# A change to a kernel

A Trainium2 kernel in raw Bass for eight cores. Each change is traced through the code before it is run; then its result is given, and at the end why.

## The inputs

From the reference program:

~~~python
kernel_name = 'mk_sandwich_d1_jaxref_2048_acc702'
def setup_inputs(seed: int = 0):
    np.random.seed(seed)
    _w = jnp.asarray
    def _L0_attn_setup():
        import jax, jax.numpy as jnp
        import numpy as np
        B, L, C, K = (4, 1024, 32, 64)
        key = jax.random.key(seed)
        k1, k2, k3, k4, k5 = jax.random.split(key, 5)
        scale = 1.0 / np.sqrt(K)
        return {'x': jax.random.normal(k1, (B, L, C * K), dtype=jnp.float32), 'Wqkv': jax.random.normal(k2, (C, K, 3 * K), dtype=jnp.float32) * scale, 'bqkv': jax.random.normal(k3, (C, 3 * K), dtype=jnp.float32) * 0.02, 'Wout': jax.random.normal(k4, (K, K), dtype=jnp.float32) * scale, 'bout': jax.random.normal(k5, (K,), dtype=jnp.float32) * 0.02}
    _L0_attn_in = _L0_attn_setup()
    def _L0_ffn_setup():
        import jax, jax.numpy as jnp
        import numpy as np
        DIM_IN = 2048
        DIM_HIDDEN = 8192
        key = jax.random.key(seed)
        k_x, k_g, k_u, k_d = jax.random.split(key, 4)
        s_in = 1.0 / np.sqrt(DIM_IN)
        s_hid = 1.0 / np.sqrt(DIM_HIDDEN)
        x = jax.random.normal(k_x, (4, 2048, DIM_IN), dtype=jnp.float32)
        w_gate = jax.random.uniform(k_g, (DIM_HIDDEN, DIM_IN), jnp.float32, -s_in, s_in)
        w_up = jax.random.uniform(k_u, (DIM_HIDDEN, DIM_IN), jnp.float32, -s_in, s_in)
        w_down = jax.random.uniform(k_d, (DIM_IN, DIM_HIDDEN), jnp.float32, -s_hid, s_hid)
        return {'x': x, 'w_gate': w_gate, 'w_up': w_up, 'w_down': w_down}
    _L0_ffn_in = _L0_ffn_setup()
    _d = {
        "L0_attn_x": _L0_attn_in["x"],
        "L0_attn_Wqkv": _L0_attn_in["Wqkv"],
        "L0_attn_bqkv": _L0_attn_in["bqkv"],
        "L0_attn_Wout": _L0_attn_in["Wout"],
        "L0_attn_bout": _L0_attn_in["bout"],
        "L0_ffn_w_gate": _L0_ffn_in["w_gate"],
        "L0_ffn_w_up": _L0_ffn_in["w_up"],
        "L0_ffn_w_down": _L0_ffn_in["w_down"],
    }
    _x0 = _d["L0_attn_x"]
    _d["L0_attn_x"] = jax.random.normal(jax.random.fold_in(jax.random.key(seed), 1), (4, 4096, 2048), dtype=_x0.dtype)
    del _x0
    return _d
~~~

## The kernel

This version passes the check below. Parts that the changes do not touch are left out, as marked.

~~~python
import numpy as np
import concourse.bass as bass
import concourse.mybir as mybir
from concourse.bass_utils import run_bass_kernel_spmd
F32 = mybir.dt.float32
BF16 = mybir.dt.bfloat16
AF = mybir.ActivationFunctionType
ALU = mybir.AluOpType
NCORES = 8
D = 2048
HID = 8192
TOK = 2048
T = 128
NC = TOK // T
W = 512
NW = TOK // W
# ... lines 17 to 23 stand in the diff
NR = 4
NCAST = 8
def atoms(g):
    s = g - FFN0
    if s < 0 or s >= 64 * NW:
        return []
    w, r = divmod(s, 64)
    return [(w, a) for a in range(3 * r // 2, 3 * (r + 1) // 2)]
def piece(a):
    if a < 32:
        return "gu", 0, a
    if a < 48:
        return "down", 0, a - 32
    if a < 80:
        return "gu", 1, a - 16
    return "down", 1, a - 80
def build_program():
    nc = bass.Bass("TRN2", target_bir_lowering=False)
    xH = nc.dram_tensor("xH", [TOK, D], F32, kind="ExternalInput").ap()
# ... lines 43 to 52 left out
    x2h = nc.dram_tensor("x2h", [TOK, D], BF16, kind="Internal").ap()
    xnh = nc.dram_tensor("xnh", [TOK, D], BF16, kind="Internal").ap()
    yT = nc.dram_tensor("yT", [D, TOK], F32, kind="ExternalOutput").ap()
    yv = yT.rearrange("(fp p) tok -> p fp tok", p=128)
    A_ = nc.alloc_sbuf_tensor
# ... lines 58 to 68 left out
    xb_sb = [A_(f"xb_sb{i}", [128, NFT * T], BF16) for i in range(NX)]
    sq_sb = A_("sq_sb", [128, NFT * T], BF16)
    xn1_sb = A_("xn1_sb", [128, NFT * T], BF16)
    es_sb = A_("es_sb", [128, NE * 4096], BF16)
    q_sb = [A_(f"q_sb{i}", [128, 16 * T], BF16) for i in range(2)]
    k_sb = [A_(f"k_sb{i}", [128, 32 * T], BF16) for i in range(2)]
    v_sb = [A_(f"v_sb{i}", [128, 16 * T], BF16) for i in range(2)]
# ... lines 76 to 79 left out
    ao_sb = A_("ao_sb", [128, NFT * T], BF16)
    a_sb = {n: A_(f"a_sb{n}", [128, T], BF16) for n in (1, 2, 3)}
    b_sb = {n: A_(f"b_sb{n}", [128, T], BF16) for n in (1, 2, 3)}
    mean_sb = A_("mean_sb", [128, T], F32)
    msq_sb = A_("msq_sb", [128, T], F32)
    var_sb = A_("var_sb", [128, T], F32)
    xn2_sb = A_("xn2_sb", [128, 4 * NFT * T], BF16)
    gated_sb = A_("gated_sb", [128, 32 * W], BF16)
    y2_sb = A_("y2_sb", [128, NFT * W], BF16)
    e1_sb = A_("e1_sb", [128, W], F32)
    m_sb = [A_(f"m_sb{i}", [128, W], BF16) for i in range(2)]
    sqw_sb = [A_(f"sqw_sb{i}", [128, W], BF16) for i in range(2)]
    x2s_sb = [A_(f"x2s_sb{i}", [128, W], BF16) for i in range(2)]
    outs_sb = A_("outs_sb", [128, W], F32)
    a4_sb = A_("a4_sb", [128, W], BF16)
    b4_sb = A_("b4_sb", [128, W], BF16)
    mean4_sb = A_("mean4_sb", [128, W], F32)
    P_ = nc.alloc_psum_tensor
    fps = [P_(f"fps{i}", [128, 512], F32) for i in range(4)]
    acc = [P_(f"acc{i}", [128, 512], F32) for i in range(2)]
    mps = [P_(f"mps{i}", [128, 512], F32) for i in range(2)]
    xn2v = xn2_sb.ap().rearrange("p (c f t) -> p c f t", c=4, f=NFT)
    aov = ao_sb.ap().rearrange("p (f t) -> p f t", f=NFT)
    def es(n):
        return es_sb.ap()[:, (n % NE) * 4096:(n % NE + 1) * 4096]
    S_ = nc.alloc_semaphore
    d_wq, d_wout, d_bias = S_("d_wq"), S_("d_wout"), S_("d_bias")
# ... lines 107 to 115 stand in the diff
    d_end = [S_(f"d_end{i}") for i in range(8)]
    p_st = {n: S_(f"p_st{n}") for n in (1, 2, 3)}
    p_qkv, p_acc, p_tile, p_st4 = S_("p_qkv"), S_("p_acc"), S_("p_tile"), S_("p_st4")
    a_sq = {n: S_(f"a_sq{n}") for n in (1, 2, 3)}
    a_rs = {n: S_(f"a_rs{n}") for n in (1, 2, 3)}
    a_qkv, a_ao, a_exp, a_rz = S_("a_qkv"), S_("a_ao"), S_("a_exp"), S_("a_rz")
    a_sig, a_y2, a_sq4, a_rs4 = S_("a_sig"), S_("a_y2"), S_("a_sq4"), S_("a_rs4")
    v_init = S_("v_init")
# ... lines 124 to 132 stand in the diff
        o = 2 * 4096 + 1024 * (dt % 8)
# ... lines 134 to 143 stand in the diff
                tensor.matmul(out=mps[bank].ap()[:, 0:T], lhsT=ones_sb.ap(),
                              rhs=src.ap()[:, ft * T:(ft + 1) * T],
                              start=(ft == 0), stop=(ft == NFT - 1), skip_group_check=True)
            tensor.wait_ge(a_sq[k], c + 1)
            for ft in range(NFT):
                mm = tensor.matmul(out=mps[bank].ap()[:, T:2 * T], lhsT=ones_sb.ap(),
                                   rhs=sq_sb.ap()[:, ft * T:(ft + 1) * T],
                                   start=(ft == 0), stop=(ft == NFT - 1), skip_group_check=True)
            mm.then_inc(p_st[k], 1)
        def in_stats(c):
            tensor.wait_ge(d_x[c % NX], x_count(c))
            if c == 0:
                tensor.wait_ge(v_init, 1)
            else:
                tensor.wait_ge(a_qkv, 8 * c)
            stats(1, c, xb_sb[c % NX], 0)
        def out_stats(c):
            tensor.wait_ge(a_ao, 4 * c + 4)
# ... lines 162 to 187 stand in the diff
                        cp, r0, r1, blk = 4 * u + i, 64 * b, 64 * b + 64, 16
                    else:
                        cp, r0, r1 = 8 * (u % 2) + 4 * b + i, 0, 128
                        blk = 0 if u < 6 else 32
                    mm = tensor.matmul(
                        out=mps[b].ap()[:, i * T:(i + 1) * T],
                        lhsT=wq_sb.ap()[r0:r1, (blk + cp) * 128:(blk + cp + 1) * 128],
                        rhs=xn1_sb.ap()[r0:r1, cp * T:(cp + 1) * T],
                        start=True, stop=True)
            mm.then_inc(p_qkv, 1)
        def accumulate(n):
            half, jj = n // 8, n % 8
            tensor.wait_ge(v_p, n + 1)
            if jj == 0:
                if n == 0:
                    tensor.wait_ge(d_wout, 16)
                else:
                    tensor.wait_ge(a_ao, 2 * half)
            pv = es(n).rearrange("p (j m s t) -> p j s m t", j=2, m=16, s=2)
# ... lines 207 to 210 left out
                            out=acc[mh].ap()[64 * par:64 * par + 64, :],
                            lhsT=wout_sb.ap()[:, 64 * par:64 * par + 64],
                            rhs=pv[:, j, par, 8 * mh:8 * mh + 8, :],
                            start=(jj == 0 and j == 0), stop=(jj == 7 and j == 1),
                            tile_position=(0, 64 * par), skip_group_check=True)
            mm.then_inc(p_acc, 1)
        def stats4(w, dt):
            tensor.wait_ge(v_y2, 16 * w + dt + 1)
            tensor.matmul(out=fps[2].ap(), lhsT=ones_sb.ap(),
                          rhs=y2_sb.ap()[:, dt * W:(dt + 1) * W],
                          start=(dt == 0), stop=(dt == NFT - 1))
            tensor.wait_ge(a_sq4, 16 * w + dt + 1)
            tensor.matmul(out=fps[3].ap(), lhsT=ones_sb.ap(), rhs=sqw_sb[dt % 2].ap(),
                          start=(dt == 0), stop=(dt == NFT - 1)).then_inc(p_st4, 1)
        def gate_up(w, a, h):
            n = 64 * w + h
            fb = 2 * (h % 2)
            for i in range(2):
                t = 192 * w + 2 * a + i
# ... lines 230 to 237 stand in the diff
                    tensor.wait_ge(v_gated, n - 1)
                if h == 32:
                    tensor.wait_ge(a_y2, 16 * w + 15 + i)
                elif h == 0 and w > 0:
                    tensor.wait_ge(v_y2, 16 * (w - 1) + 15 + i)
                elif h == 1 and w > 0:
                    tensor.wait_ge(v_ln4, 4 * (w - 1) + 3)
                for ft in range(NFT):
                    mm = tensor.matmul(out=fps[fb + i].ap(),
                                       lhsT=ring_sb[t % NR].ap()[:, ft * 128:(ft + 1) * 128],
                                       rhs=xn2v[:, :, ft, :],
                                       start=(ft == 0), stop=(ft == NFT - 1))
                mm.then_inc(p_tile, 1)
        def down(w, a, hh, dt):
            for i in range(2):
                t = 192 * w + 2 * a + i
                tensor.wait_ge(d_ring[t % NR], 16 * (t // NR + 1))
                if i == 0:
                    if dt == 0:
                        tensor.wait_ge(v_gated, 64 * w + 32 * hh + 31)
                    elif dt >= 2 and hh == 0:
                        tensor.wait_ge(a_y2, 16 * w + dt - 1)
                    elif dt >= 2:
                        tensor.wait_ge(v_y2, 16 * w + dt - 1)
                for sh in range(16):
# ... lines 263 to 265 left out
                    mm = tensor.matmul(out=fps[dt % 2].ap(),
                                       lhsT=ring_sb[t % NR].ap()[:, sh * 128:(sh + 1) * 128],
                                       rhs=gated_sb.ap()[:, ht * W:(ht + 1) * W],
                                       start=(ht == 0), stop=(ht == 31))
                mm.then_inc(p_tile, 1)
# ... lines 271 to 273 left out
            kind, hh, i = piece(a)
            if kind == "gu":
                gate_up(w, a, i)
                if i == 0 and w > 0:
                    stats4(w - 1, 14)
                    stats4(w - 1, 15)
            else:
                down(w, a, hh, i)
        in_stats(0)
        for u in range(8):
            qkv(0, u)
        for g in range(NSTEP):
            c, k = divmod(g, 16)
            if 2 <= g < NOP + 2:
                accumulate(g - 2)
            at = atoms(g)
            if at:
                ffn(*at[0])
# ... lines 292 to 305 stand in the diff
        stats4(NW - 1, 14)
        stats4(NW - 1, 15)
    def dve_program(vector):
        vector.memset(ones_sb.ap(), 1.0).then_inc(v_init, 1)
        vector.memset(cst_sb.ap()[:, 0:1], EPS)
        vector.memset(cst_sb.ap()[:, 1:2], 1.0).then_inc(v_init, 1)
        def norm_math(k, c):
            sem, n0, bank = v_ln[k], 4 * c, 1 if k == 3 else 0
            vector.wait_ge(p_st[k], c + 1)
            vector.tensor_scalar_mul(out=mean_sb.ap(), in0=mps[bank].ap()[:, 0:T],
                                     scalar1=1.0 / D).then_inc(sem, 1)
            vector.wait_ge(sem, n0 + 1)
            vector.tensor_mul(out=msq_sb.ap(), in0=mean_sb.ap(), in1=mean_sb.ap()).then_inc(sem, 1)
            vector.wait_ge(sem, n0 + 2)
            vector.scalar_tensor_tensor(out=var_sb.ap(), in0=mps[bank].ap()[:, T:2 * T],
                                        scalar=1.0 / D, in1=msq_sb.ap(), op0=ALU.mult,
# ... lines 322 to 335 stand in the diff
            q = q_sb[c % 2].ap().rearrange("p (j t) -> p j t", j=16)[:, 2 * jj:2 * jj + 2, ts]
            k = k_sb[c % 2].ap().rearrange("p (e t) -> p e t", e=32)[:, :, ts]
            s = es(n).rearrange("p (j e t) -> p j e t", j=2, e=32)
            if n % 16 == 0:
                vector.wait_ge(a_qkv, 8 * c + 6)
            if n >= NE:
                vector.wait_ge(p_acc, n - NE + 1)
            vector.tensor_tensor(out=s, in0=q.unsqueeze(2).broadcast_to([128, 2, 32, 64]),
                                 in1=k.unsqueeze(1).broadcast_to([128, 2, 32, 64]),
                                 op=ALU.mult).then_inc(v_s, 1)
        def row_sums(n):
            e = es(n).rearrange("p (j x) -> p j x", j=2)
            z = zs_sb.ap().rearrange("p (j x) -> p j x", j=2)
            vector.wait_ge(a_exp, n + 1)
            vector.tensor_add(out=z, in0=e[:, :, 0:1024], in1=e[:, :, 1024:2048]).then_inc(v_z, 1)
            for i, ww in enumerate((512, 256, 128)):
                vector.wait_ge(v_z, 5 * n + 1 + i)
                vector.tensor_add(out=z[:, :, 0:ww], in0=z[:, :, 0:ww],
# ... lines 354 to 359 left out
        def weigh(n):
# ... lines 361 to 366 left out
            if n % 16 == 0:
                vector.wait_ge(a_qkv, 8 * c + 8)
# ... lines 369 to 374 left out
            vector.tensor_tensor(out=p, in0=p,
                                 in1=u.unsqueeze(2).broadcast_to([128, 2, 32, 64]),
                                 op=ALU.mult).then_inc(v_p, 1)
        def gated(w, h):
# ... lines 379 to 383 left out
            vector.wait_ge(p_tile, 192 * w + 2 * (h + 16 * (h // 32)) + 2)
            vector.wait_ge(v_t1, n + 1)
            if h == 32:
                vector.wait_ge(p_tile, 192 * w + 96)
            elif h == 0 and w > 0:
                vector.wait_ge(p_tile, 192 * w)
            vector.tensor_mul(out=gated_sb.ap()[:, hs * W:(hs + 1) * W],
                              in0=m_sb[pb].ap(), in1=fps[fb + 1].ap()).then_inc(v_gated, 1)
        def add_half(w, dt):
            y = y2_sb.ap()[:, dt * W:(dt + 1) * W]
            vector.wait_ge(p_tile, 192 * w + 160 + 2 * dt + 2)
            if dt == 0:
                vector.wait_ge(a_y2, 16 * w + 16)
            vector.tensor_add(out=y, in0=y, in1=fps[dt % 2].ap()).then_inc(v_y2, 1)
        def out_math(w):
            n0 = 4 * w
            vector.wait_ge(p_st4, 16 * w + 16)
            vector.tensor_scalar_mul(out=mean4_sb.ap(), in0=fps[2].ap(),
                                     scalar1=1.0 / D).then_inc(v_ln4, 1)
            vector.wait_ge(v_ln4, n0 + 1)
            vector.tensor_mul(out=e1_sb.ap(), in0=mean4_sb.ap(),
                              in1=mean4_sb.ap()).then_inc(v_ln4, 1)
            vector.wait_ge(v_ln4, n0 + 2)
            vector.scalar_tensor_tensor(out=e1_sb.ap(), in0=fps[3].ap(), scalar=1.0 / D,
                                        in1=e1_sb.ap(), op0=ALU.mult,
# ... lines 409 to 433 stand in the diff
                gated(w, i)
                if i == 0 and w > 0:
                    out_math(w - 1)
                elif i == 1 and w > 0:
                    out_shift(w - 1)
            elif hh == 1:
# ... lines 440 to 445 stand in the diff
            if k == 1 and c + 1 < NC:
# ... lines 447 to 454 stand in the diff
            if late:
                ffn(*late[0])
            if g < NOP:
                row_sums(g)
            if 1 <= g <= NOP:
                weigh(g - 1)
# ... lines 461 to 478 stand in the diff
            scalar.activation(out=sq_sb.ap(), in_=src.ap(), func=AF.Square).then_inc(a_sq[k], 1)
        def in_squares(c):
# ... lines 481 to 510 stand in the diff
            scalar.wait_ge(p_qkv, 8 * c + u + 1)
            if c == 0 and u == 0:
                scalar.wait_ge(d_bias, 64)
            if c >= 2:
                if u == 0:
                    scalar.wait_ge(v_s, 16 * (c - 1))
                elif u == 6:
                    scalar.wait_ge(v_u, 16 * (c - 1))
            for b in range(2):
                for i in range(4):
                    if u < 4:
                        e = 2 * (4 * u + i) + b
                        dst, bias, col = k_sb[c % 2], bk_sb, e
                    else:
                        cp = 8 * (u % 2) + 4 * b + i
                        dst, bias, col = (q_sb[c % 2], bq_sb, cp) if u < 6 else (v_sb[c % 2], bv_sb, cp)
                    op = scalar.activation(out=dst.ap()[:, col * T:(col + 1) * T],
                                           in_=mps[b].ap()[:, i * T:(i + 1) * T],
                                           func=AF.Identity, bias=bias.ap()[:, col:col + 1])
            op.then_inc(a_qkv, 1)
# ... lines 531 to 537 stand in the diff
                    in_=acc[mh].ap().rearrange("p (m t) -> p m t", m=8), func=AF.Identity,
                    bias=bo_sb.ap()[:, 0:1]).then_inc(a_ao, 1)
        def exps(n):
            scalar.wait_ge(v_s, n + 1)
            scalar.activation(out=es(n), in_=es(n), func=AF.Exp, scale=0.125).then_inc(a_exp, 1)
        def inv_z(n):
            scalar.wait_ge(v_z, 5 * n + 5)
            if n >= 2:
                scalar.wait_ge(v_u, n - 1)
            scalar.activation(out=rz_sb[n % 2].ap(), in_=zf_sb[n % 2].ap(),
                              func=AF.Ln).then_inc(a_rz, 1)
            scalar.wait_ge(a_rz, 2 * n + 1)
            scalar.activation(out=rz_sb[n % 2].ap(), in_=rz_sb[n % 2].ap(), func=AF.Exp,
                              scale=-1.0).then_inc(a_rz, 1)
        def sigmoid(w, h):
            n, pb, fb = 64 * w + h, h % 2, 2 * (h % 2)
            scalar.wait_ge(p_tile, 192 * w + 2 * (h + 16 * (h // 32)) + 1)
            if n >= 1:
                scalar.wait_ge(a_sig, 3 * n)
            if h == 1 and w > 0:
                scalar.wait_ge(a_rs4, 2 * w)
            scalar.activation(out=e1_sb.ap(), in_=fps[fb].ap(), func=AF.Exp,
                              scale=-1.0).then_inc(a_sig, 1)
            scalar.wait_ge(a_sig, 3 * n + 1)
            scalar.activation(out=e1_sb.ap(), in_=e1_sb.ap(), func=AF.Ln,
                              bias=1.0).then_inc(a_sig, 1)
            scalar.wait_ge(a_sig, 3 * n + 2)
            if n >= 2:
                scalar.wait_ge(v_gated, n - 1)
            scalar.activation(out=m_sb[pb].ap(), in_=e1_sb.ap(), func=AF.Exp,
                              scale=-1.0).then_inc(a_sig, 1)
# ... lines 569 to 575 stand in the diff
            scalar.wait_ge(v_y2, 16 * w + dt + 1)
            if 16 * w + dt >= 2:
                scalar.wait_ge(p_st4, 16 * w + dt - 1)
            scalar.activation(out=sqw_sb[dt % 2].ap(), in_=y2_sb.ap()[:, dt * W:(dt + 1) * W],
                              func=AF.Square).then_inc(a_sq4, 1)
        def rstd4(w):
            scalar.wait_ge(v_ln4, 4 * w + 3)
            scalar.activation(out=e1_sb.ap(), in_=e1_sb.ap(), func=AF.Ln,
# ... lines 584 to 590 stand in the diff
            kind, hh, i = piece(a)
            if kind == "gu":
                if i == 0 and w > 0:
                    out_squares4(w - 1, 15)
                sigmoid(w, i)
                if i == 0 and w > 0:
                    rstd4(w - 1)
            elif hh == 0:
                keep_half(w, i)
            elif i >= 1:
                out_squares4(w, i - 1)
        in_squares(0)
        rstd(1, 0)
        for u in range(8):
            qkv(0, u)
        exps(0)
        for g in range(NSTEP):
            c, k = divmod(g, 16)
            if k == 0 and c + 1 < NC:
                in_squares(c + 1)
            elif k == 1 and c + 1 < NC:
                rstd(1, c + 1)
            if 1 <= c <= NC:
                if k == 2:
# ... lines 615 to 626 stand in the diff
            if g < NOP:
                inv_z(g)
            if k == 1 and 1 <= c <= NC:
                attn_out(c - 1, 1)
# ... lines 631 to 639 stand in the diff
        out_squares4(NW - 1, 15)
        rstd4(NW - 1)
# ... lines 642 to 648 stand in the diff
            kind, hh, i = piece(t // 2)
            if kind == "gu":
                src = (wgT if t % 2 == 0 else wuT)[i * 128:(i + 1) * 128, :]
            else:
                r0 = ((2 * hh + t % 2) * 16 + i) * 128
                src = wdT[r0:r0 + 128, :]
            if t >= NCAST:
# ... lines 656 to 776 stand in the diff
            sync.dma_start(out=sb.ap(), in_=dr).then_inc(d_bias, 16)
        def tile(t):
            i = t % 192
            if t < 192:
                sync.wait_ge(d_cast[t % NCAST], 16 * (t // NCAST + 1))
            if t >= NR:
                sync.wait_ge(p_tile, t - NR + 1)
            sync.dma_start(out=ring_sb[t % NR].ap(),
# ... lines 785 to 818 stand in the diff
            sync.wait_ge(d_end[i], 32)
    with nc.Block() as block:
        @block.tensor
        def _(tensor):
            pe_program(tensor)
        @block.vector
        def _(vector):
            dve_program(vector)
        @block.scalar
        def _(scalar):
            act_program(scalar)
        @block.gpsimd
        def _(gpsimd):
            pool_program(gpsimd)
        @block.sync
        def _(sync):
            sp_program(sync)
    return nc
_PROG = [None]
def _host_inputs(L0_attn_x, L0_attn_Wqkv, L0_attn_bqkv, L0_attn_Wout,
# ... lines 839 to 873 left out
    bq = np.ascontiguousarray(np.concatenate(
        [qpart[0::2].T, qpart[1::2].T], axis=0))
    bv = np.ascontiguousarray(np.concatenate(
        [vpart[0::2].T, vpart[1::2].T], axis=0))
    bk = np.ascontiguousarray(np.concatenate([kpart.T, kpart.T], axis=0))
# ... lines 879 to 881 left out
    for i in range(NCORES):
        xs = xt[i * TOK:(i + 1) * TOK]
        xHc = np.ascontiguousarray(
            xs.reshape(NC, T, NFT, 128).transpose(0, 3, 2, 1)
# ... lines 886 to 893 left out
def kernel(L0_attn_x, L0_attn_Wqkv, L0_attn_bqkv, L0_attn_Wout, L0_attn_bout,
# ... lines 895 to 901 left out
    parts = [np.asarray(r["yT"]).T for r in res.results]
    out = np.concatenate(parts, axis=0).reshape(4, 4096, D)
    return np.ascontiguousarray(out, dtype=np.float32)
~~~

## The check

Each version is built for the chip and then run in the instruction-level simulator with its race detector on. The run must end, and the outputs must be finite and agree with the reference within bounds. A version can fail by a data race, a semaphore race, a deadlock, NaN or inf, wrong values, a read of memory that it has not written, or a refusal by the build. The simulator fills memory that was never written with NaN and refuses most reads of bytes that still belong to an earlier tile.

## Change 1, to the kernel above

~~~diff
--- before.py
+++ after.py
@@ -17,7 +17,7 @@
 NFT = D // 128
 EPS = 1e-5
 NOP = 256
-FFN0 = 75
+FFN0 = 70
 NSTEP = FFN0 + 64 * NW
 NE = 4
 NX = 4
@@ -107,9 +107,9 @@
     d_x = [S_(f"d_x{i}") for i in range(NX)]
     d_cast = [S_(f"d_cast{i}") for i in range(NCAST)]
     d_ring = [S_(f"d_ring{i}") for i in range(NR)]
-    d_spill = S_("d_spill")
-    d_stage = [S_(f"d_stage{i}") for i in range(4)]
-    d_xn2 = [S_(f"d_xn2{i}") for i in range(4)]
+    d_spill = [S_(f"d_spill{i}") for i in range(NX)]
+    d_stage = [S_(f"d_stage{i}") for i in range(3)]
+    d_xn2 = [S_(f"d_xn2{i}") for i in range(3)]
     d_res = [S_(f"d_res{i}") for i in range(2)]
     d_out = S_("d_out")
     d_last = [S_(f"d_last{i}") for i in range(4)]
@@ -124,9 +124,8 @@
     v_ln = {n: S_(f"v_ln{n}") for n in (1, 2, 3)}
     v_s, v_z, v_u, v_p = S_("v_s"), S_("v_z"), S_("v_u"), S_("v_p")
     v_t1, v_gated, v_y2, v_ln4 = S_("v_t1"), S_("v_gated"), S_("v_y2"), S_("v_ln4")
-    v_fin = S_("v_fin")
-    g_xn1, g_x2, g_xn2, g_fin = S_("g_xn1"), S_("g_x2"), S_("g_xn2"), S_("g_fin")
-    g_end = S_("g_end")
+    v_xn1, v_x2, v_xn2 = S_("v_xn1"), S_("v_x2"), S_("v_xn2")
+    v_fin, v_end = S_("v_fin"), S_("v_end")
     def x_count(c):
         return 16 * (c // NX + 1)
     def end_slot(dt):
@@ -134,10 +133,8 @@
         return es_sb.ap()[:, o:o + 1024].bitcast(F32)
     def end_x2(dt):
         return es_sb.ap()[:, 0:2 * 4096].rearrange("p (c f t) -> p c f t", c=4, f=NFT)[:, :, dt, :]
-    def on_pool(dt):
-        return dt % 3 == 2
-    def end_count(dt):
-        return sum(on_pool(i) == on_pool(dt) for i in range(dt + 1))
+    def direct(c):
+        return c < 4 or c % 4 == 3
     def pe_program(tensor):
         def stats(k, c, src, bank):
             for ft in range(NFT):
@@ -162,26 +159,24 @@
             tensor.wait_ge(a_qkv, min(8 * (c + 2), 8 * NC))
             stats(3, c, ao_sb, 1)
         def res_stats(c):
-            tensor.wait_ge(g_x2, 3 * c + 3)
+            tensor.wait_ge(v_x2, 3 * c + 3)
             if c + 2 < NC:
-                tensor.wait_ge(a_qkv, 8 * (c + 2) + 1)
+                tensor.wait_ge(v_ln[1], 4 * (c + 2) + 3)
             elif c == NC - 1:
                 tensor.wait_ge(v_ln[2], 4 * (c - 1) + 3)
             stats(2, c, xb_sb[c % NX], 0)
         def qkv(c, u):
             if u == 0:
-                tensor.wait_ge(g_xn1, 2 * c + 2)
-                tensor.wait_ge(v_ln[1], 4 * c + 3)
+                tensor.wait_ge(v_xn1, 2 * c + 2)
                 if c == 0:
                     tensor.wait_ge(d_wq, 16)
                 elif c == 1:
                     tensor.wait_ge(a_qkv, 8)
                 else:
                     tensor.wait_ge(v_ln[3], 4 * (c - 2) + 3)
+                    tensor.wait_ge(v_ln[2], 4 * (c - 2) + 3)
             else:
                 tensor.wait_ge(a_qkv, 8 * c + u)
-                if u == 1 and c >= 2:
-                    tensor.wait_ge(v_ln[2], 4 * (c - 2) + 3)
             for i in range(4):
                 for b in range(2):
                     if u < 4:
@@ -230,8 +225,10 @@
                 tensor.wait_ge(d_ring[t % NR], 16 * (t // NR + 1))
                 if i == 0:
                     if h == 0:
-                        for cl in range(4):
-                            tensor.wait_ge(d_xn2[cl], 16 * (w + 1))
+                        if w > 0:
+                            for cl in range(3):
+                                tensor.wait_ge(d_xn2[cl], 16 * w)
+                        tensor.wait_ge(v_xn2, 2 * (4 * w + 4))
                     if n >= 2:
                         tensor.wait_ge(v_t1, n - 1)
                 elif n >= 2:
@@ -292,14 +289,12 @@
             if c + 1 < NC:
                 if k == 0:
                     in_stats(c + 1)
-                elif k == 5:
-                    qkv(c + 1, 0)
-                elif 8 <= k < 15:
+                elif 7 <= k < 15:
                     qkv(c + 1, k - 7)
             if 1 <= c <= NC:
                 if k == 2:
                     out_stats(c - 1)
-                elif k == 6:
+                elif k == 4:
                     res_stats(c - 1)
             if len(at) > 1:
                 ffn(*at[1])
@@ -322,14 +317,42 @@
                                         op1=ALU.subtract).then_inc(sem, 1)
         def norm_shift(k, c):
             vector.wait_ge(a_rs[k], 2 * c + 2)
-            if k == 1 and c > 0:
-                vector.wait_ge(g_xn1, 2 * c)
-            elif k == 3 and c > 0:
-                vector.wait_ge(g_x2, 3 * c)
-            elif k == 2 and c > 0:
-                vector.wait_ge(g_xn2, 2 * c)
             vector.tensor_mul(out=b_sb[k].ap(), in0=mean_sb.ap(),
                               in1=a_sb[k].ap()).then_inc(v_ln[k], 1)
+        def bc(t):
+            return t.ap().unsqueeze(1).broadcast_to([128, NFT, T])
+        def normed_in(c):
+            xb = xb_sb[c % NX].ap().rearrange("p (f t) -> p f t", f=NFT)
+            xn = xn1_sb.ap().rearrange("p (f t) -> p f t", f=NFT)
+            vector.wait_ge(d_x[c % NX], x_count(c))
+            if c >= 1:
+                vector.wait_ge(p_qkv, 8 * c)
+            vector.tensor_mul(out=xn, in0=xb, in1=bc(a_sb[1])).then_inc(v_xn1, 1)
+            vector.wait_ge(v_xn1, 2 * c + 1)
+            vector.wait_ge(v_ln[1], 4 * c + 4)
+            vector.tensor_sub(out=xn, in0=xn, in1=bc(b_sb[1])).then_inc(v_xn1, 1)
+        def residual(c):
+            xb = xb_sb[c % NX].ap().rearrange("p (f t) -> p f t", f=NFT)
+            vector.wait_ge(p_st[3], c + 1)
+            vector.tensor_mul(out=aov, in0=aov, in1=bc(a_sb[3])).then_inc(v_x2, 1)
+            vector.wait_ge(v_x2, 3 * c + 1)
+            vector.wait_ge(v_ln[3], 4 * c + 4)
+            vector.tensor_sub(out=aov, in0=aov, in1=bc(b_sb[3])).then_inc(v_x2, 1)
+            vector.wait_ge(v_x2, 3 * c + 2)
+            vector.tensor_add(out=xb, in0=xb, in1=aov).then_inc(v_x2, 1)
+        def normed_res(c):
+            xb = xb_sb[c % NX].ap().rearrange("p (f t) -> p f t", f=NFT)
+            if direct(c):
+                xn = xn2v[:, c % 4]
+                if c >= 4:
+                    vector.wait_ge(p_tile, 192 * (c // 4 - 1) + 160)
+            else:
+                xn = sq_sb.ap().rearrange("p (f t) -> p f t", f=NFT)
+                vector.wait_ge(p_st[2], c + 1)
+            vector.tensor_mul(out=xn, in0=xb, in1=bc(a_sb[2])).then_inc(v_xn2, 1)
+            vector.wait_ge(v_xn2, 2 * c + 1)
+            vector.wait_ge(v_ln[2], 4 * c + 4)
+            vector.tensor_sub(out=xn, in0=xn, in1=bc(b_sb[2])).then_inc(v_xn2, 1)
         def scores(n):
             c, half, jj = n // 16, n // 8 % 2, n % 8
             ts = slice(64 * half, 64 * half + 64)
@@ -409,25 +432,37 @@
                                         op1=ALU.subtract).then_inc(v_ln4, 1)
         def out_shift(w):
             vector.wait_ge(a_rs4, 2 * w + 2)
-            if w > 0:
-                vector.wait_ge(g_fin, 48 * w)
             vector.tensor_mul(out=b4_sb.ap(), in0=mean4_sb.ap(),
                               in1=a4_sb.ap()).then_inc(v_ln4, 1)
+        def final(w, dt):
+            n = 16 * w + dt
+            y = y2_sb.ap()[:, dt * W:(dt + 1) * W]
+            if dt == 0:
+                vector.wait_ge(v_ln4, 4 * w + 4)
+            vector.tensor_mul(out=y, in0=y, in1=a4_sb.ap()).then_inc(v_fin, 1)
+            vector.wait_ge(v_fin, 3 * n + 1)
+            vector.tensor_sub(out=y, in0=y, in1=b4_sb.ap()).then_inc(v_fin, 1)
+            vector.wait_ge(v_fin, 3 * n + 2)
+            vector.wait_ge(d_res[dt % 2], 16 * (n // 2 + 1))
+            if n >= 1:
+                vector.wait_ge(d_out, 16 * n)
+            vector.tensor_add(out=outs_sb.ap(), in0=x2s_sb[dt % 2].ap(),
+                              in1=y).then_inc(v_fin, 1)
         def last_tile(dt):
-            n0 = 3 * (end_count(dt) - 1)
             y = y2_sb.ap()[:, dt * W:(dt + 1) * W]
-            vector.tensor_mul(out=y, in0=y, in1=a4_sb.ap()).then_inc(v_fin, 1)
-            vector.wait_ge(v_fin, n0 + 1)
-            vector.tensor_sub(out=y, in0=y, in1=b4_sb.ap()).then_inc(v_fin, 1)
-            vector.wait_ge(v_fin, n0 + 2)
-            if dt < 2:
+            if dt == 0:
+                vector.wait_ge(v_ln4, 4 * NW)
                 for i in range(4):
                     vector.wait_ge(d_last[i], 16)
+            vector.tensor_mul(out=y, in0=y, in1=a4_sb.ap()).then_inc(v_end, 1)
+            vector.wait_ge(v_end, 3 * dt + 1)
+            vector.tensor_sub(out=y, in0=y, in1=b4_sb.ap()).then_inc(v_end, 1)
+            vector.wait_ge(v_end, 3 * dt + 2)
             if dt >= 8:
                 vector.wait_ge(d_end[dt % 8], 16)
             vector.tensor_add(out=end_slot(dt).rearrange("p (c t) -> p c t", c=4),
                               in0=y.rearrange("p (c t) -> p c t", c=4),
-                              in1=end_x2(dt)).then_inc(v_fin, 1)
+                              in1=end_x2(dt)).then_inc(v_end, 1)
         def ffn(w, a):
             kind, hh, i = piece(a)
             if kind == "gu":
@@ -440,6 +475,7 @@
                 add_half(w, i)
         norm_math(1, 0)
         norm_shift(1, 0)
+        normed_in(0)
         scores(0)
         for g in range(NSTEP):
             c, k = divmod(g, 16)
@@ -447,8 +483,12 @@
                 norm_math(1, c + 1)
             elif k == 3 and 1 <= c <= NC:
                 norm_math(3, c - 1)
-            elif k == 7 and 1 <= c <= NC:
+            elif k == 4 and 1 <= c <= NC:
+                residual(c - 1)
+            elif k == 5 and 1 <= c <= NC:
                 norm_math(2, c - 1)
+            elif k == 6 and 1 <= c <= NC:
+                normed_res(c - 1)
             if g + 1 < NOP:
                 scores(g + 1)
             late = atoms(g - 1)[1:]
@@ -461,18 +501,21 @@
             at = atoms(g)
             if at:
                 ffn(*at[0])
+            w, r = divmod(g - FFN0, 64)
+            if 1 <= w < NW and 4 <= r < 20:
+                final(w - 1, r - 4)
             if k == 1 and c + 1 < NC:
                 norm_shift(1, c + 1)
+                normed_in(c + 1)
             elif k == 3 and 1 <= c <= NC:
                 norm_shift(3, c - 1)
-            elif k == 7 and 1 <= c <= NC:
+            elif k == 5 and 1 <= c <= NC:
                 norm_shift(2, c - 1)
         ffn(*atoms(NSTEP - 1)[1])
         out_math(NW - 1)
         out_shift(NW - 1)
         for dt in range(NFT):
-            if not on_pool(dt):
-                last_tile(dt)
+            last_tile(dt)
     def act_program(scalar):
         scalar.wait_ge(v_init, 2)
         def squares(k, c, src):
@@ -481,30 +524,36 @@
             scalar.wait_ge(d_x[c % NX], x_count(c))
             if c >= 1:
                 scalar.wait_ge(p_st[1], c)
-            if c >= 3:
+            if c >= 3 and direct(c - 3):
                 scalar.wait_ge(p_st[2], c - 2)
+            elif c >= 3:
+                scalar.wait_ge(d_stage[(c - 3) % 4], 16 * ((c - 3) // 4))
             squares(1, c, xb_sb[c % NX])
         def out_squares(c):
             scalar.wait_ge(p_st[1], min(c + 3, NC))
-            if c >= 1:
-                scalar.wait_ge(p_st[2], c)
             scalar.wait_ge(a_ao, 4 * c + 4)
             squares(3, c, ao_sb)
         def res_squares(c):
-            scalar.wait_ge(g_x2, 3 * c + 3)
+            scalar.wait_ge(v_x2, 3 * c + 3)
+            scalar.dma_start(out=x2h[c * 128:(c + 1) * 128, :],
+                             in_=xb_sb[c % NX].ap()).then_inc(d_spill[c % NX], 16)
             scalar.wait_ge(p_st[3], c + 1)
             squares(2, c, xb_sb[c % NX])
+        def stage(c):
+            scalar.wait_ge(v_xn2, 2 * c + 2)
+            scalar.dma_start(out=xnh[c * 128:(c + 1) * 128, :],
+                             in_=sq_sb.ap()).then_inc(d_stage[c % 4], 16)
         def rstd(k, c):
             scalar.wait_ge(v_ln[k], 4 * c + 3)
             scalar.activation(out=var_sb.ap(), in_=var_sb.ap(), func=AF.Ln,
                               bias=EPS).then_inc(a_rs[k], 1)
             scalar.wait_ge(a_rs[k], 2 * c + 1)
             if k == 1 and c > 0:
-                scalar.wait_ge(g_xn1, 2 * c)
+                scalar.wait_ge(v_xn1, 2 * c)
             elif k == 3 and c > 0:
-                scalar.wait_ge(g_x2, 3 * c)
+                scalar.wait_ge(v_x2, 3 * c)
             elif k == 2 and c > 0:
-                scalar.wait_ge(g_xn2, 2 * c)
+                scalar.wait_ge(v_xn2, 2 * c)
             scalar.activation(out=a_sb[k].ap(), in_=var_sb.ap(), func=AF.Exp,
                               scale=-0.5).then_inc(a_rs[k], 1)
         def qkv(c, u):
@@ -531,7 +580,7 @@
         def attn_out(c, half):
             scalar.wait_ge(p_acc, 16 * c + 8 * half + 8)
             if half == 0 and c > 0:
-                scalar.wait_ge(g_x2, 3 * c)
+                scalar.wait_ge(v_x2, 3 * c)
             for mh in range(2):
                 scalar.activation(
                     out=aov[:, 8 * mh:8 * mh + 8, 64 * half:64 * half + 64],
@@ -569,7 +618,7 @@
         def keep_half(w, dt):
             scalar.wait_ge(p_tile, 192 * w + 64 + 2 * dt + 2)
             if w > 0:
-                scalar.wait_ge(g_fin, 3 * (16 * (w - 1) + dt) + 3)
+                scalar.wait_ge(v_fin, 3 * (16 * (w - 1) + dt) + 3)
             scalar.activation(out=y2_sb.ap()[:, dt * W:(dt + 1) * W], in_=fps[dt % 2].ap(),
                               func=AF.Copy).then_inc(a_y2, 1)
         def out_squares4(w, dt):
@@ -584,7 +633,7 @@
                               bias=EPS).then_inc(a_rs4, 1)
             scalar.wait_ge(a_rs4, 2 * w + 1)
             if w > 0:
-                scalar.wait_ge(g_fin, 48 * w)
+                scalar.wait_ge(v_fin, 48 * w)
             scalar.activation(out=a4_sb.ap(), in_=e1_sb.ap(), func=AF.Exp,
                               scale=-0.5).then_inc(a_rs4, 1)
         def ffn(w, a):
@@ -615,12 +664,15 @@
                     out_squares(c - 1)
                 elif k == 3:
                     rstd(3, c - 1)
-                elif k == 6:
-                    res_squares(c - 1)
-                elif k == 7:
+                elif k == 5:
                     rstd(2, c - 1)
             if g + 1 < NOP:
                 exps(g + 1)
+            if 1 <= c <= NC:
+                if k == 4:
+                    res_squares(c - 1)
+                elif k == 6 and not direct(c - 1):
+                    stage(c - 1)
             at = atoms(g)
             if at:
                 ffn(*at[0])
@@ -631,9 +683,7 @@
             if k == 9 and c < NC:
                 attn_out(c, 0)
             if c + 1 < NC:
-                if k == 5:
-                    qkv(c + 1, 0)
-                elif 8 <= k < 15:
+                if 7 <= k < 15:
                     qkv(c + 1, k - 7)
             if len(at) > 1:
                 ffn(*at[1])
@@ -642,7 +692,8 @@
     def pool_program(gpsimd):
         def load_x(c):
             if c >= NX:
-                gpsimd.wait_ge(d_stage[c % 4], 16 * (c // 4))
+                gpsimd.wait_ge(d_spill[c % NX], 16 * (c // NX))
+                gpsimd.wait_ge(v_xn2, 2 * (c - NX + 1))
             gpsimd.dma_start(out=xb_sb[c % NX].ap(),
                              in_=xH[c * 128:(c + 1) * 128, :]).then_inc(d_x[c % NX], 16)
         def cast(t):
@@ -656,121 +707,36 @@
                 gpsimd.wait_ge(d_cast[t % NCAST], 16 * (t // NCAST))
             gpsimd.dma_start(out=wc[t * 128:(t + 1) * 128, :],
                              in_=src).then_inc(d_cast[t % NCAST], 16)
-        def bc(t):
-            return t.ap().unsqueeze(1).broadcast_to([128, NFT, T])
-        def normed_in(c):
-            xb = xb_sb[c % NX].ap().rearrange("p (f t) -> p f t", f=NFT)
-            xn = xn1_sb.ap().rearrange("p (f t) -> p f t", f=NFT)
-            gpsimd.wait_ge(a_rs[1], 2 * c + 2)
-            gpsimd.wait_ge(d_x[c % NX], x_count(c))
-            if c >= 1:
-                gpsimd.wait_ge(p_qkv, 8 * c)
-            gpsimd.tensor_tensor(out=xn, in0=xb, in1=bc(a_sb[1]), op=ALU.mult).then_inc(g_xn1, 1)
-            gpsimd.wait_ge(g_xn1, 2 * c + 1)
-            gpsimd.wait_ge(v_ln[1], 4 * c + 4)
-            gpsimd.tensor_tensor(out=xn, in0=xn, in1=bc(b_sb[1]),
-                                 op=ALU.subtract).then_inc(g_xn1, 1)
-        def residual(c):
-            xb = xb_sb[c % NX].ap().rearrange("p (f t) -> p f t", f=NFT)
-            gpsimd.wait_ge(a_rs[3], 2 * c + 2)
-            gpsimd.wait_ge(p_st[3], c + 1)
-            gpsimd.tensor_tensor(out=aov, in0=aov, in1=bc(a_sb[3]), op=ALU.mult).then_inc(g_x2, 1)
-            gpsimd.wait_ge(g_x2, 3 * c + 1)
-            gpsimd.wait_ge(v_ln[3], 4 * c + 4)
-            gpsimd.tensor_tensor(out=aov, in0=aov, in1=bc(b_sb[3]),
-                                 op=ALU.subtract).then_inc(g_x2, 1)
-            gpsimd.wait_ge(g_x2, 3 * c + 2)
-            gpsimd.tensor_tensor(out=xb, in0=xb, in1=aov, op=ALU.add).then_inc(g_x2, 1)
-            gpsimd.wait_ge(g_x2, 3 * c + 3)
-            gpsimd.dma_start(out=x2h[c * 128:(c + 1) * 128, :],
-                             in_=xb_sb[c % NX].ap()).then_inc(d_spill, 16)
-        def normed_res(c):
-            xb = xb_sb[c % NX].ap().rearrange("p (f t) -> p f t", f=NFT)
-            gpsimd.wait_ge(a_rs[2], 2 * c + 2)
-            gpsimd.wait_ge(p_st[2], c + 1)
-            gpsimd.wait_ge(d_spill, 16 * (c + 1))
-            gpsimd.tensor_tensor(out=xb, in0=xb, in1=bc(a_sb[2]), op=ALU.mult).then_inc(g_xn2, 1)
-            gpsimd.wait_ge(g_xn2, 2 * c + 1)
-            gpsimd.wait_ge(v_ln[2], 4 * c + 4)
-            gpsimd.tensor_tensor(out=xb, in0=xb, in1=bc(b_sb[2]),
-                                 op=ALU.subtract).then_inc(g_xn2, 1)
-            gpsimd.wait_ge(g_xn2, 2 * c + 2)
-            gpsimd.dma_start(out=xnh[c * 128:(c + 1) * 128, :],
-                             in_=xb_sb[c % NX].ap()).then_inc(d_stage[c % 4], 16)
         def fetch_res(w, dt):
             n = 16 * w + dt
             if n >= 2:
-                gpsimd.wait_ge(g_fin, 3 * (n - 2) + 3)
+                gpsimd.wait_ge(v_fin, 3 * (n - 2) + 3)
             src = x2h[w * W:(w + 1) * W, dt * 128:(dt + 1) * 128].rearrange("(c p) t -> p c t", p=128)
             gpsimd.dma_start(out=x2s_sb[dt % 2].ap().rearrange("p (c t) -> p c t", c=4),
                              in_=src).then_inc(d_res[dt % 2], 16)
-        def final(w, dt):
-            n = 16 * w + dt
-            y = y2_sb.ap()[:, dt * W:(dt + 1) * W]
-            if dt == 0:
-                gpsimd.wait_ge(v_ln4, 4 * w + 4)
-            gpsimd.tensor_tensor(out=y, in0=y, in1=a4_sb.ap(), op=ALU.mult).then_inc(g_fin, 1)
-            gpsimd.wait_ge(g_fin, 3 * n + 1)
-            gpsimd.tensor_tensor(out=y, in0=y, in1=b4_sb.ap(), op=ALU.subtract).then_inc(g_fin, 1)
-            gpsimd.wait_ge(g_fin, 3 * n + 2)
-            gpsimd.wait_ge(d_res[dt % 2], 16 * (n // 2 + 1))
-            if n >= 1:
-                gpsimd.wait_ge(d_out, 16 * n)
-            gpsimd.tensor_tensor(out=outs_sb.ap(), in0=x2s_sb[dt % 2].ap(), in1=y,
-                                 op=ALU.add).then_inc(g_fin, 1)
-            gpsimd.wait_ge(g_fin, 3 * n + 3)
+        def write_out(w, dt):
+            gpsimd.wait_ge(v_fin, 3 * (16 * w + dt) + 3)
             gpsimd.dma_start(out=yv[:, dt:dt + 1, w * W:(w + 1) * W],
                              in_=outs_sb.ap().unsqueeze(1)).then_inc(d_out, 16)
-        def last_tile(dt):
-            n0 = 3 * (end_count(dt) - 1)
-            y = y2_sb.ap()[:, dt * W:(dt + 1) * W]
-            if n0 == 0:
-                gpsimd.wait_ge(v_ln4, 4 * NW)
-                for i in range(4):
-                    gpsimd.wait_ge(d_last[i], 16)
-            gpsimd.tensor_tensor(out=y, in0=y, in1=a4_sb.ap(), op=ALU.mult).then_inc(g_end, 1)
-            gpsimd.wait_ge(g_end, n0 + 1)
-            gpsimd.tensor_tensor(out=y, in0=y, in1=b4_sb.ap(), op=ALU.subtract).then_inc(g_end, 1)
-            gpsimd.wait_ge(g_end, n0 + 2)
-            if dt >= 8:
-                gpsimd.wait_ge(d_end[dt % 8], 16)
-            gpsimd.tensor_tensor(out=end_slot(dt).rearrange("p (c t) -> p c t", c=4),
-                                 in0=y.rearrange("p (c t) -> p c t", c=4), in1=end_x2(dt),
-                                 op=ALU.add).then_inc(g_end, 1)
         load_x(0)
         gpsimd.dma_start(out=wq_sb.ap(), in_=wqkv_d).then_inc(d_wq, 16)
         load_x(1)
         gpsimd.dma_start(out=wout_sb.ap(), in_=wout_d).then_inc(d_wout, 16)
-        load_x(2)
-        load_x(3)
-        normed_in(0)
-        done = 8
-        for t in range(done):
+        x_after = {8: 2, 20: 3, 52: 4, 88: 5, 120: 6, 152: 7, 180: 8}
+        for t in range(192):
             cast(t)
-        for g in range(NSTEP):
-            c, k = divmod(g, 16)
-            if k == 2 and c + 1 < NC:
-                normed_in(c + 1)
-            if 1 <= c <= NC:
-                if k == 4:
-                    residual(c - 1)
-                elif k == 8:
-                    normed_res(c - 1)
-                elif k == 10 and c + 3 < NC:
-                    load_x(c + 3)
-            for _ in range(1 if g < FFN0 else 2):
-                if done < 192:
-                    cast(done)
-                    done += 1
-            w, r = divmod(g - FFN0, 64)
-            if 1 <= w < NW:
-                if 4 <= r < 20:
-                    final(w - 1, r - 4)
-                if 2 <= r < 18:
-                    fetch_res(w - 1, r - 2)
-        for dt in range(NFT):
-            if on_pool(dt):
-                last_tile(dt)
+            if t in x_after:
+                load_x(x_after[t])
+        for w in range(1, NW):
+            for c in range(4 * w + 5, min(4 * w + 7, NC)):
+                load_x(c)
+            fetch_res(w - 1, 0)
+            for dt in range(NFT):
+                if dt + 1 < NFT:
+                    fetch_res(w - 1, dt + 1)
+                write_out(w - 1, dt)
+            for c in range(4 * w + 7, min(4 * w + 9, NC)):
+                load_x(c)
         gpsimd.wait_ge(d_out, 16 * 16 * (NW - 1))
     def sp_program(sync):
         for sb, dr in ((bq_sb, bq_d), (bk_sb, bk_d), (bv_sb, bv_d), (bo_sb, bo_d)):
@@ -785,34 +751,27 @@
                            in_=wc[i * 128:(i + 1) * 128, :]).then_inc(d_ring[t % NR], 16)
         def normed(w, cl):
             c = 4 * w + cl
-            if w > 0:
-                sync.wait_ge(p_tile, 192 * (w - 1) + 160)
-            sync.wait_ge(d_stage[cl], 16 * (w + 1))
+            sync.wait_ge(p_tile, 192 * (w - 1) + 160)
+            sync.wait_ge(d_stage[cl], 16 * w)
             sync.dma_start(out=xn2_sb.ap()[:, cl * 2048:(cl + 1) * 2048],
                            in_=xnh[c * 128:(c + 1) * 128, :]).then_inc(d_xn2[cl], 16)
         for t in range(NR):
             tile(t)
-        for cl in range(4):
-            normed(0, cl)
         for t in range(NR, 192 * NW):
             w, i = divmod(t, 192)
-            if i == 0:
-                normed(w, 3)
             tile(t)
             if i == 160 + NR and w + 1 < NW:
                 for cl in range(3):
                     normed(w + 1, cl)
-        sync.wait_ge(d_spill, 16 * NC)
+        for i in range(NX):
+            sync.wait_ge(d_spill[i], 16 * (NC // NX))
         sync.wait_ge(p_acc, NOP)
         for i in range(4):
             c = NC - 4 + i
             sync.dma_start(out=es_sb.ap()[:, i * 2048:(i + 1) * 2048],
                            in_=x2h[c * 128:(c + 1) * 128, :]).then_inc(d_last[i], 16)
         for dt in range(NFT):
-            if on_pool(dt):
-                sync.wait_ge(g_end, 3 * end_count(dt))
-            else:
-                sync.wait_ge(v_fin, 3 * end_count(dt))
+            sync.wait_ge(v_end, 3 * dt + 3)
             sync.dma_start(out=yv[:, dt:dt + 1, (NW - 1) * W:NW * W],
                            in_=end_slot(dt).unsqueeze(1)).then_inc(d_end[dt % 8], 16)
         for i in range(8):
~~~

### Trace

1. Inventory, in diff order.
- `FFN0` 75→70 (`NSTEP` 326).
- `d_spill` is split by `NX`; `d_stage` and `d_xn2` shrink to three; the `g_*` semaphores become `v_*`.
- `direct(c)` replaces `on_pool`/`end_count`.
- PE: `res_stats` moves to k=4, `qkv` to k=7..14, and the gate reads `xn2_sb` after `v_xn2`.
- DVE gains `normed_in`, `residual`, `normed_res`, `final` and every `last_tile`.
- ACT: new `in_squares` waits, one wait dropped from `out_squares`, the x2h spill, and `stage` reading `sq_sb`.
- Pool keeps only DMAs, reordered. SP `normed` runs for w≥1, cl 0..2.

2. `FFN0` and the first FFN tile: does h=0 of w=0 see all of `xn2_sb`? Chunks 0..3 are direct, and `normed_res(3)` runs at g=64+6=70. The PE waits `v_xn2` >= 2*4=8, which is that chunk's second increment. The DVE runs it early in step 70, before any FFN atom, so the wait can be met. For w=1, `normed_res(7)` runs at g=134 and waits `p_tile` >= 160. PE passes atom 79 near g=70+53=123, so that is reachable too. For w=3, chunk 15 is at g=262=70+192, the same pattern. Chunks 4..6 come through `d_xn2[0..2]` >= 16*w.

3. Semaphore indices: does `d_stage[c % 4]` leave its three entries? `stage` is skipped when c%4==3, so indices are 0..2. Chunk 4 makes `d_stage[0]` 16, and `normed(1,0)` asks 16*1. Chunk 12 makes it 48, and `normed(3,0)` asks 48. Counts agree.

4. PSUM banks of the statistics. `res_stats(c)` writes bank 0 after `v_ln[1]` >= 4(c+2)+3 for c up to 13, so `norm_math(1, c+2)` has read it; for c=14 the `a_qkv` wait of `out_stats(14)` serves, and for c=15 the `v_ln[2]` wait. `qkv(c,0)` now waits on both `v_ln[3]` and `v_ln[2]` at 4(c-2)+3 before writing either bank. The dropped `v_ln[1]` wait is covered because `v_xn1` >= 2c+2 follows `norm_math(1,c)` on DVE.

5. Can the k=4..6 chain lock? At g=16m+4 DVE runs `residual`, ACT after `exps` runs `res_squares`, and PE after one FFN atom A runs `res_stats`. Atom A needs DVE's atom A-2 (ACT's, through `a_y2`, where A is a `down` atom with hh=0), finished in step g-1. DVE's `norm_math(2)` comes one step later and ACT's `rstd(2)` at k=5 follows it. `norm_shift(2)` ends step 5 and `normed_res` is at step 6. No cycle appears.

6. `a_sb`/`b_sb` reuse. `norm_shift(k,c)` lost its reader waits, but it waits `a_rs[k]` >= 2c+2, and `rstd` waited `v_xn1` 2c, `v_x2` 3c or `v_xn2` 2c before that increment. The earlier readers are done.

7. Pool order. `load_x(8)` after cast 180 waits `v_xn2` >= 10 (g=86), while the PE at g=86 needs about tile 48. `load_x(9)`, `load_x(10)` wait for g=102 and 118, before final(0) at g=138. `load_x(11)` follows the write-outs at about g=154 and is needed at g=160. `load_x(15)` follows g≈218 and is needed at g=224. `fetch_res(0)` reads spilled chunks 0..3, whose `d_spill` counts `load_x(4..7)` already waited on. For w=3, chunks 8..11 are covered by `load_x(12..15)`. Each wait can be met.

8. `final` and the tail. `outs_sb` is guarded by `d_out` >= 16*n, `x2s_sb` by `d_res`, and refetch by `v_fin`. `keep_half` waits `v_fin` 3(16(w-1)+dt)+3. `out_shift` is ordered after old `b4_sb` readers through `a_rs4`, because `rstd4` waits `v_fin` 48*w. `last_tile` counts 3 per tile, and SP waits `v_end` 3dt+3. These match.

9. `sq_sb` has a new role: for non-direct c, `normed_res` writes it and `stage(c)` has a DMA read it, announced by `d_stage[c % 4]`. Who waits before overwriting it? `in_squares(c)` has `scalar.wait_ge(d_stage[(c - 3) % 4], 16 * ((c - 3) // 4))`. First case: `stage(4)` at g=86, `in_squares(7)` at g=96, asking `d_stage[0]` >= 16. Middle case: `stage(9)` at g=166, `in_squares(12)` at g=176, asking `d_stage[1]` >= 32. Both close, and `out_squares` two steps later is on ACT behind them.

10. Last trips. `in_squares(c + 1)` is only called while c+1<16, so its last call is `in_squares(15)` at g=224, which covers chunk 12. Chunk 13 is non-direct (13%4=1): `stage(13)` issues at g=14*16+6=230. The next writer of `sq_sb` is `out_squares(14)` at g=15*16+2=242. Its waits are `p_st[1]` >= min(17,16)=16, met by `in_stats(15)` at g=224, and `a_ao` >= 60, ACT's own increment. Neither follows the DMA.

11. Is there an indirect order? The DMA's completion raises only `d_stage[1]` to 48. The only remaining waiter is SP in `normed(3,1)`, which first waits `p_tile` >= 192*2+160=544, reached near g=70+128+53=251. ACT at g=242 cannot inherit it. ACT issuing the DMA earlier gives no order either: the Trainium skill's DMA page says the completion semaphore is the order a kernel author has. `load_x` does not help, because it waits on `d_spill` and `v_xn2`. So the DMA's read of `sq_sb` and the Square's write to it are unordered.

12. Same question for chunk 14: `stage(14)` at g=246, `out_squares(15)` at g=258. SP's `normed(3,2)` and later ring tiles probably order this one through `p_tile`, so it is secondary. In the removed code, xnh was staged from `xb_sb`, so `sq_sb` had no DMA reader.

13. Weighing. Counts, banks and slot reuse close, and no cycle was found. The unordered pair at `stage(13)`/`out_squares(14)` exists on every schedule, even though the DMA will usually have ended about twelve steps earlier. With the race detector on, a data race on `sq_sb` is forecast as the first failure.

Verdict before the run: it fails with a data race (chance of passing: 8 in 100).

### Result

The version failed with a data race.

~~~text
RaceCondition: Single-core race (core 0)
WRITE(sq_sb) without proper synchronization with prior op READ(sq_sb) that updates d_stage1 to 48, but this WRITE only waited on d_stage1 >= 32. The prior op is SDMA packets on HWDGE queue of Activation (qActDynamicHW) engines 0,1,2,3,4,5,6,7,8,9,10,11,12,13,14,15 (#21 on engine 0).
Prior Instruction I-31130 : ACT DMACopy out=[dt.bfloat16@xnh_set+3407872:[[2048, 128], [1, 2048]]] in=[dt.bfloat16@sq_sb_set:[[2048, 128], [1, 2048]]] queue=qActDynamicHW mode=Copy oob_is_err=True cce_op=AluOpType.bypass single_packet=False ant_dge_precooked=True  update:S[d_stage1]+=16
Current Instruction I-31440 : ACT Activation out=[dt.bfloat16@sq_sb_set:[[2048, 128], [1, 2048]]] in=[dt.bfloat16@ao_sb_set:[[2048, 128], [1, 2048]], 0, 1, 0] func=ActivationFunctionType.Square  update:S[a_sq3]++1
~~~

## Trying a fix

Steps 10 and 11 found this fault: the prior DMACopy raising `d_stage1` to 48 is `stage(13)`, the Square with `a_sq3` is `out_squares(14)`, and the 32 is the wait inherited from `in_squares(12)`. Step 12's `stage(14)` and `out_squares(15)` need the same wait.

~~~diff
--- before.py
+++ after.py
@@ -532,4 +532,6 @@
         def out_squares(c):
             scalar.wait_ge(p_st[1], min(c + 3, NC))
+            if c + 2 >= NC:
+                scalar.wait_ge(d_stage[(c - 1) % 4], 16 * ((c - 1) // 4))
             scalar.wait_ge(a_ao, 4 * c + 4)
             squares(3, c, ao_sb)
~~~

For c of 14 and 15 the new wait asks `d_stage[1]` and `d_stage[2]` for 48, exactly the third increment of each. Both DMAs are issued earlier on ACT, so no cycle arises. Earlier chunks keep the wait in `in_squares`. `normed_res(14)` inherits the order through `p_st[2]`. The remaining risk is a hidden race in the last FFN window or the tail, whose counts appear to close. Chance of passing: 87 in 100.

The patched version passed the check.

The run confirms that nothing further fails once both waits are in; the patched version was not run on a chip. The wait in `out_squares(14)` cures the race. "need the same wait" overstates `out_squares(15)`: SP passes `normed(3,2)` before `tile(549)`, and ACT's atom 83 at g=253 waits through `v_y2` for `p_tile` >= 550. That second wait is redundant; leaving it out was not tested.

## Why change 1 failed

The rule that decides the case is the one that step 11 takes from the Trainium skill's DMA page: the full completion count orders a later access, while issue order does not. On a chip the Square could likewise replace bytes before they reach xnh, spoiling chunk 13. The gap of about twelve steps makes this unlikely in practice (not run).

Before the change `load_x` waited on `d_stage` before refilling `xb_sb`, and the last chunks' buffers were not refilled.

The trace in hindsight. Steps 10 and 11 decided it: the loop bound on `in_squares` leaves chunk 13 without a guard, and the remaining waiter on SP comes too late to help ACT.

Step 12's "probably" holds for chunk 14. SP waits in `normed(3,2)` before it issues the next ring tile, and ACT waits on work that used that tile before `out_squares(15)`. The passing run leaves the deadlock and count checks of steps 2 to 8 unchallenged in the simulator.

To carry over. When a buffer gains a reader in a DMA that ACT or SP issues, whose completion is awaited by a later iteration's stage, run the last trips: for chunks whose guarding iteration falls beyond the loop bound, the next compute writer needs its own wait on the full completion count, unless another chain of waits already carries that order to it.
